# A change to a kernel

A Trainium2 kernel in Tile. Each change is traced through the code before it is run; then its result is given, and at the end why.

## The inputs

The reference program's inputs, by name, type and shape:

~~~text
x: float32 [32, 64, 256]
cond_1024: float32 [32, 256]
L0_cond_W: float32 [256, 512]
L0_cond_b: float32 [256]
L0_cond_alpha: float32 [256]
L0_ffn_W_A: float32 [8, 64, 256]
L0_ffn_W_B: float32 [8, 512, 64]
L0_ffn_W_up: float32 [8, 512, 256]
L0_ffn_W_down: float32 [8, 256, 512]
L1_cond_Wx: float32 [256, 256]
L1_cond_Wh: float32 [256, 256]
L1_cond_b: float32 [256]
L1_ffn_w1: float32 [1024, 256]
L1_ffn_w2: float32 [256, 1024]
~~~

## The kernel

This version passes the check below. Parts that the changes do not touch are left out, as marked.

~~~python
from contextlib import ExitStack
import concourse.bass as bass
import concourse.tile as tile
from concourse import mybir
from concourse._compat import with_exitstack
from concourse.masks import make_identity
F32 = mybir.dt.float32
BF = mybir.dt.bfloat16
I32 = mybir.dt.int32
U32 = mybir.dt.uint32
AF = mybir.ActivationFunctionType
ALU = mybir.AluOpType
AX = mybir.AxisListType
PSUM = bass.MemoryType.PSUM
DRAM = bass.MemoryType.DRAM
SP = mybir.EngineType.SP
P = 128
B, T, D = 32, 64, 256
KC = D // P
TB = 256
NB = B * T // TB
NS = TB // B
TT = TB // P
# ... lines 24 to 42 stand in the diff
HID = 1024
HC = HID // P
EPS = 1e-5
MAGIC = 1.5 * 2.0**23
@with_exitstack
def two_layer_kernel(
    ctx: ExitStack,
    tc: tile.TileContext,
    x_tok: bass.AP,
    x_t: bass.AP,
# ... lines 53 to 66 left out
):
    nc = tc.nc
    const = ctx.enter_context(tc.tile_pool(name="const", bufs=1))
    keep = ctx.enter_context(tc.tile_pool(name="keep", bufs=1))
    blk = ctx.enter_context(tc.tile_pool(name="blk", bufs=3))
    work = ctx.enter_context(tc.tile_pool(name="work", bufs=3))
    small = ctx.enter_context(tc.tile_pool(name="small", bufs=4))
    wts_p = ctx.enter_context(tc.tile_pool(name="wts_p", bufs=WB))
    dram = ctx.enter_context(tc.tile_pool(name="dram", bufs=1, space=DRAM))
    ps_s = ctx.enter_context(tc.tile_pool(name="ps_s", bufs=2, space=PSUM))
    ps_g = ctx.enter_context(tc.tile_pool(name="ps_g", bufs=1, space=PSUM))
    ps_u = ctx.enter_context(tc.tile_pool(name="ps_u", bufs=1, space=PSUM))
    ps_m = ctx.enter_context(tc.tile_pool(name="ps_m", bufs=3, space=PSUM))
    def load(ap, tag, eng=None):
        t = const.tile(list(ap.shape), F32, tag=tag, name=tag)
        (eng or nc.sync).dma_start(out=t, in_=ap)
        return t
    def load_bias(ap, tag):
# ... lines 85 to 113 stand in the diff
    nc.gpsimd.affine_select(
        out=before_f, in_=ones[:, 0:P], pattern=[[1, P]], compare_op=ALU.is_gt,
        fill=0.0, base=0, channel_multiplier=-1,
    )
    before = const.tile([P, P], BF, tag="before", name="before")
    nc.vector.tensor_copy(before, before_f)
    half = const.tile([P, TT, 2], F32, tag="half", name="half")
# ... lines 121 to 157 stand in the diff
        for i in range(3):
            rows = slice(32 * i, 32 * (i + 1))
            nc.vector.tensor_copy(part, t)
            nc.vector.tensor_copy(out3[rows, :], part[rows, :])
# ... lines 162 to 169 stand in the diff
    nc.gpsimd.memset(magic, MAGIC)
    leak1 = const.tile([P, KC], F32, tag="leak1", name="leak1")
# ... lines 172 to 184 stand in the diff
            nc.sync.dma_start(
                out=w_ab[par::2, h * R : (h + 1) * R, 0:WBC].rearrange("q r f -> r q f"),
                in_=w_b[par * R : (par + 1) * R, :, h * WBC : (h + 1) * WBC],
            )
    for kc in range(KC):
        for h in range(2):
            c0 = WBC + kc * P + h * R
            nc.sync.dma_start(
# ... lines 193 to 204 stand in the diff
                nc.tensor.matmul(
# ... lines 206 to 212 stand in the diff
            for kc in range(KC):
                for j in range(G):
                    f = c * P + j * GW
                    nc.tensor.matmul(
                        pst[j * GW : (j + 1) * GW, c, s], w[:, kc, f : f + GW], hp[:, kc, :],
                        start=False, stop=(kc == KC - 1), skip_group_check=True,
                    )
# ... lines 220 to 226 stand in the diff
        s = slice(t * B, (t + 1) * B)
        if t:
            hp = hs[k][:, :, (t - 1) * B : t * B]
        else:
            hp = hs[k - 1][:, :, TB - B : TB] if k else condT
        v = small.tile([P, KC, B], F32, tag="v", name="v")
        nc.vector.tensor_tensor(v, hp, leak, ALU.mult)
        recur(ps1[k], wc, hp, t)
        g = small.tile([P, KC, B], F32, tag="g", name="g")
        nc.scalar.activation(g, ps1[k][:, :, s], AF.Sigmoid)
        gz = small.tile([P, KC, B], F32, tag="gz", name="gz")
        nc.vector.tensor_tensor(gz, g, xT[k][:, :, s], ALU.mult)
        pre = small.tile([P, KC, B], F32, tag="pre", name="pre")
        nc.vector.tensor_tensor(pre, gz, v, ALU.add)
        nc.scalar.activation(hs[k][:, :, s], pre, AF.Tanh)
# ... lines 242 to 275 stand in the diff
            bestf.unsqueeze(2).to_broadcast([P, TT * 2, E]), ALU.is_equal,
        )
# ... lines 278 to 292 stand in the diff
            for u in range(tt):
                nc.tensor.matmul(pr[:, tt, :], ones_b, both[:, u, :], start=False, stop=False)
            nc.tensor.matmul(pr[:, tt, :], before, both[:, tt, :], start=False, stop=True)
        for tt in range(TT):
            nc.vector.tensor_tensor(taken, taken, both[:, tt, :], ALU.add)
        row = small.tile([P, TT, E], F32, tag="row", name="row")
        nc.vector.tensor_tensor(row, pr, ebase.unsqueeze(1).to_broadcast([P, TT, E]), ALU.add)
        mine = small.tile([P, TT * 2, E], F32, tag="mine", name="mine")
        mine4 = mine.rearrange("p (t i) e -> p t i e", t=TT)
        for i in range(2):
            nc.vector.tensor_tensor(mine4[:, :, i, :], sel4[:, :, i, :], row, ALU.mult)
        slot = small.tile([P, TT * 2], I32, tag="slot", name="slot")
        slot_f = small.tile([P, TT * 2], F32, tag="slot_f", name="slot_f")
# ... lines 306 to 316 stand in the diff
            out=xg_rows[:, :],
            out_offset=bass.IndirectOffsetOnAxis(ap=slot, axis=0),
            in_=rows, in_offset=None, bounds_check=E * REG - 1, oob_is_err=True,
        )
        for _, other in scatters + [(k, z) for z in spare]:
            tc.declare_no_dep(s.ins, other.ins, reason="rows of their own")
        for k0, other in fetches:
# ... lines 324 to 330 stand in the diff
            return
# ... lines 332 to 388 stand in the diff
    wab, wue, wde, xg, xgT, ghT, aT, ys = {}, {}, {}, {}, {}, {}, {}, {}
# ... lines 390 to 400 stand in the diff
        f = nc.sync.dma_start(out=xg[i], in_=xg_rows[bass.ds(r_i, P), :])
        for k0, other in scatters:
            if k0 > k:
                tc.declare_no_dep(f.ins, other.ins, reason="a tile that was full before")
        if k < NB - 1:
            for other in behind + spare:
                tc.declare_no_dep(f.ins, other.ins, reason="a tile that was full before")
        fetches.append((k, f))
        wab[i] = wts_p.tile([P, WBC + WAC], F32, tag="wab", name=f"wab{i}")
        nc.sync.dma_start(out=wab[i], in_=w_ab[bass.ds(e_i, 1)].rearrange("o p c -> (o p) c"))
        wue[i] = wts_p.tile([P, KC, F], F32, tag="wue", name=f"wue{i}")
# ... lines 412 to 414 left out
    def t_turn(i):
        pt = ps_m.tile([P, KC, P], F32, tag="m", name="ptx")
# ... lines 417 to 420 left out
    def t_gh(i):
        pt = ps_m.tile([P, P], F32, tag="m", name="pgh")
        for kc in range(KC):
# ... lines 424 to 459 left out
    def t_down(i):
        y = ps_m.tile([P, D], F32, tag="m", name="y")
        for f in range(FC):
            nc.tensor.matmul(
                y, aT[i][:, f, :], wde[i][:, f, :],
                start=(f == 0), stop=(f == FC - 1),
            )
            if f == 1:
                yield
        ys[i] = work.tile([P, D], F32, tag="ys", name=f"ys{i}")
        nc.scalar.activation(ys[i], y, AF.Identity, scale=xg[i][:, D + 1 : D + 2])
        s = nc.gpsimd.indirect_dma_start(
            out=yd_rows[:, :],
            out_offset=bass.IndirectOffsetOnAxis(ap=xg[i][:, D : D + 1].bitcast(I32), axis=0),
            in_=ys[i][:, :], in_offset=None, bounds_check=YROWS - 1, oob_is_err=True,
        )
        for other in stores:
            tc.declare_no_dep(s.ins, other.ins, reason="rows of their own, or read by nobody")
        stores.append(s)
    def tiles():
        loaded = 0
        for j in range(-2, NT + 1):
            while ready[0] < min(j + 3, NT):
                yield None
            while loaded < min(j + 1 + AHEAD, ready[0]):
                t_load(loaded)
                loaded += 1
            if 0 <= j < NT:
                t_g(j)
                yield 0.7
                for _ in t_up(j):
                    yield 0.9
                yield 0.9
# ... lines 493 to 498 stand in the diff
                for _ in t_down(j - 1):
                    yield 0.9
                yield 0.9
    acc, yk = {}, {}
    def fetch(k):
        acc[k] = wts_p.tile([P, TT, D], F32, tag="wab", name=f"acc{k}")
        nc.sync.dma_start(out=acc[k], in_=x_tok[:, k])
        yk[k] = wts_p.tile([P, 2, TT, D], F32, tag="wde", name=f"yk{k}")
        for i in range(2):
            r0 = i * B * T + k * TB
            nc.sync.dma_start(
                out=yk[k][:, i], in_=yd_rows[r0 : r0 + TB, :].rearrange("(t p) d -> p t d", p=P)
            )
    def combine(k):
        for i in range(2):
            nc.vector.tensor_tensor(acc[k], acc[k], yk[k][:, i], ALU.add)
    ps2 = {}
    xn, pre2 = {}, {}
    def x_turn(k):
        xn[k] = work.tile([P, KC, TB], F32, tag="xn", name="xn", bufs=2)
        pt = ps_m.tile([P, KC, TB], F32, tag="m", name="pt")
        for c in range(KC):
            for tt in range(TT):
                nc.tensor.transpose(
                    pt[:, c, tt * P : (tt + 1) * P], acc[k][:, tt, c * P : (c + 1) * P], ident
                )
        nc.scalar.activation(xn[k], pt, AF.Copy)
# ... lines 526 to 533 stand in the diff
        s = slice(t * B, (t + 1) * B)
        if t:
            hp = hs2[k][:, :, (t - 1) * B : t * B]
        else:
            hp = hs2[k - 1][:, :, TB - B : TB] if k else condT
        recur(ps2[k], wh, hp, t)
# ... lines 540 to 547 stand in the diff
        pm = ps_m.tile([P, 1], F32, tag="m", name="pm")
        nc.tensor.matmul(pm, ones[:, 0:P], part, start=True, stop=True)
        s = const.tile([P, 1], F32, tag=f"s_{name}", name=f"s_{name}")
        nc.vector.tensor_scalar(s, pm, 1.0 / (P * n1 * n2), EPS, ALU.mult, ALU.max)
        inv = small.tile([P, 1], F32, tag="inv", name="inv")
        nc.vector.reciprocal(inv, s)
        q = const.tile([P, n1, n2], BF, tag=f"q_{name}", name=f"q_{name}")
        wq[name] = q if name == "w1" else q.rearrange("p k (a d) -> p (k a) d", d=D)
        ws_[name] = s
        yield
        nc.vector.tensor_scalar(src, src, inv, 1.0, ALU.mult, ALU.min)
        yield
        nc.vector.tensor_scalar(src, src, -1.0, MAGIC, ALU.max, ALU.add)
        yield
        nc.vector.tensor_scalar(q, src, -MAGIC, None, ALU.add)
        yield
    def scales(am, s_w, tag):
        n = am.shape[1]
        nc.vector.tensor_scalar(am, am, EPS, None, ALU.max)
        sc = small.tile([P, n], F32, tag=f"qs{tag}", name="qs")
        nc.vector.reciprocal(sc, am)
        nc.vector.tensor_scalar(sc, sc, 127.0, None, ALU.mult)
        dq = small.tile([P, n], F32, tag=f"dq{tag}", name="dq")
        nc.vector.tensor_scalar(dq, am, 1.0 / 127.0, s_w, ALU.mult, ALU.mult)
        return sc, dq
    def integers(r, src, sc, tag):
        n = src.shape[-1]
        nc.scalar.activation(r, src, AF.Identity, bias=magic, scale=sc)
# ... lines 576 to 640 stand in the diff
                pass
    def pull(g, cost):
        while cost > 0:
            c = next(g, None)
            if c is None:
# ... lines 646 to 714 stand in the diff
    xs = i["x"].transpose(1, 0, 2).reshape(B * T, D)
    return {
        "x_tok": xs.reshape(NB, TT, P, D).transpose(2, 0, 1, 3),
        "x_t": xs.reshape(NB, TB, KC, P).transpose(3, 0, 2, 1),
        "cond_t": split(i["cond_1024"].T, KC),
        "w_c": split(i["L0_cond_W"].T, 2 * KC),
        "b_c": i["L0_cond_b"].reshape(1, D),
        "alpha": i["L0_cond_alpha"].reshape(KC, P).T,
        "w_a": split(i["L0_ffn_W_A"].reshape(E * R, D).T, KC),
# ... lines 724 to 732 left out
def kernel(**inputs):
# ... lines 734 to 739 left out
    for name, a in _layouts({k: _np.asarray(v) for k, v in inputs.items()}).items():
        a = _np.ascontiguousarray(a)
        arrays[f"in_{name}_dram"] = a
        args.append(nc.dram_tensor(f"in_{name}_dram", a.shape, F32, kind="ExternalInput").ap())
    args.append(nc.dram_tensor("out_dram", (B * T, D), F32, kind="ExternalOutput").ap())
# ... lines 745 to 749 left out
~~~

## The check

Each version is built for the chip and then run in the instruction-level simulator with its race detector on. The run must end, and the outputs must be finite and agree with the reference within bounds. A version can fail by a data race, a semaphore race, a deadlock, NaN or inf, wrong values, a read of memory that it has not written, or a refusal by the build. The simulator fills memory that was never written with NaN and refuses most reads of bytes that still belong to an earlier tile. Tile gives a tile its slot at its first write; tiles of one tag take their slots in the order in which the code first writes them, while other ready work may be reordered; a deadlock over slots is found when the kernel is built. The race detector takes semaphore waits and drains, with what follows from them, as order. Queue order serves between TensorE's matmuls and transposes, except in the row-tile case below; on another engine it does not order a compute instruction's write after an earlier compute instruction's read, whatever the distance. It also counts as data races, when nothing orders them, two engines on one PSUM bank and 32-partition quadrant, reads included; two matmuls from different row tiles of one tiling mode into one bank and quadrant; and two Pool instructions in which different Q7 cores both read or both write the same 16 partitions, the cores being counted from each operand's start partition. A wait on an engine's compute instruction covers its earlier compute instructions. Most reads of SBUF or PSUM bytes last written under another tensor's name are refused, padding included.

## Change 1, to the kernel above

~~~diff
--- before.py
+++ after.py
@@ -24,19 +24,20 @@
 E, R, F = 8, 64, 512
 FC = F // P
 NTT = NB * TT
-ZR = TB + P
-REG = B * T + P
+JT = B * T // P + 1
+REG = (JT + 1) * P
 NT = (2 * B * T - E) // P + E
 DONE = [max(0, 2 * TB // P * (k + 1) - E + 1) for k in range(NB - 1)] + [NT]
-NS_T = NT - 2 * B * T // P
-ROWS = E * REG + NS_T * P
+ROWS = E * REG
 RW = D + 2
-YROWS = 2 * B * T + (E + NS_T) * P
+YROWS = 2 * B * T + P
 G = 4
 GW = P // G
 WBC = F // 2
 WAC = KC * P
-STEP = 1.6
+STEP = 1.5
+LAG = 5
+WARM = 0.22
 AHEAD = 3
 WB = AHEAD + 2
 XB = AHEAD + 4
@@ -85,29 +86,28 @@
         t = const.tile([3 * 32, D], F32, tag=tag, name=tag)
         nc.vector.memset(t, 0.0)
         for i in range(3):
-            nc.gpsimd.dma_start(out=t[32 * i : 32 * i + 1, :], in_=ap)
+            nc.sync.dma_start(out=t[32 * i : 32 * i + 1, :], in_=ap)
         return t
     xT = {}
     def load_xT(k):
         xT[k] = blk.tile([P, KC, TB], F32, tag="xT", name=f"xT{k}")
         nc.sync.dma_start(out=xT[k], in_=x_t[:, k])
+    warm_in = const.tile([P, 512], BF, tag="warm_in", name="warm_in")
+    nc.vector.memset(warm_in, 0.0)
+    ones = const.tile([P, TB], F32, tag="ones", name="ones")
+    nc.vector.memset(ones, 1.0)
     wc = load(w_c, "wc")
     load_xT(0)
-    condT = load(cond_t, "condT", nc.gpsimd)
-    bc3 = load_bias(b_c, "bc")
-    al = load(alpha, "al", nc.gpsimd)
+    condT = load(cond_t, "condT", nc.scalar)
+    bc1 = load(b_c, "bc1", nc.scalar)
+    al = load(alpha, "al", nc.scalar)
     load_xT(1)
     wa = load(w_a, "wa")
-    wx = load(w_x, "wx")
-    wh = load(w_h, "wh")
-    bh3 = load_bias(b_h, "bh")
-    w1f = load(w1, "wf", nc.gpsimd)
+    bc3 = load_bias(b_c, "bc")
     ident = const.tile([P, P], F32, tag="ident", name="ident")
     make_identity(nc, ident)
     ident_b = const.tile([P, P], BF, tag="identb", name="ident_b")
     nc.vector.tensor_copy(ident_b, ident)
-    ones = const.tile([P, TB], F32, tag="ones", name="ones")
-    nc.gpsimd.memset(ones, 1.0)
     ones_b = const.tile([P, P], BF, tag="onesb", name="ones_b")
     nc.gpsimd.memset(ones_b, 1.0)
     before_f = const.tile([P, P], F32, tag="before_f", name="before_f")
@@ -121,37 +121,20 @@
     nc.gpsimd.memset(half, 0.5)
     eid = const.tile([P, E], F32, tag="eid", name="eid")
     ebase = const.tile([P, E], F32, tag="ebase", name="ebase")
-    tno = const.tile([1, NT], F32, tag="tno", name="tno")
-    tnoP = const.tile([1, NT], F32, tag="tnoP", name="tnoP")
-    given = keep.tile([1, E], F32, tag="given", name="given")
-    base = keep.tile([1, E + 1], F32, tag="base", name="base")
-    cum = keep.tile([1, E + 1], F32, tag="cum", name="cum")
+    jno = const.tile([P, JT, E], F32, tag="jno", name="jno")
+    pno = const.tile([P, 1], F32, tag="pno", name="pno")
+    left = keep.tile([P, JT, E], F32, tag="left", name="left")
     htok = keep.tile([P, NTT, 2, RW], F32, tag="htok", name="htok")
-    zrow = keep.tile([P, E, RW], F32, tag="zrow", name="zrow")
-    zsp = [wts_p.tile([P, RW], F32, tag="xg", name="zsp", bufs=XB) for _ in range(NS_T)]
-    def more_constants():
-        nc.gpsimd.iota(eid, [[1, E]], channel_multiplier=0, allow_small_or_imprecise_dtypes=True)
-        nc.gpsimd.iota(ebase, [[REG, E]], channel_multiplier=0, allow_small_or_imprecise_dtypes=True)
-        nc.gpsimd.iota(tno, [[1, NT]], channel_multiplier=0, allow_small_or_imprecise_dtypes=True)
-        nc.gpsimd.iota(tnoP, [[P, NT]], channel_multiplier=0, allow_small_or_imprecise_dtypes=True)
-        nc.gpsimd.memset(given, 0.0)
-        nc.gpsimd.iota(
-            base, [[REG, E + 1]], channel_multiplier=0, allow_small_or_imprecise_dtypes=True
-        )
-        nc.gpsimd.memset(cum, 0.0)
-        nc.gpsimd.iota(
-            htok[:, :, :, D].bitcast(I32), [[P, NTT], [B * T, 2]], channel_multiplier=1
-        )
-        nc.gpsimd.memset(zrow, 0.0)
-        nc.gpsimd.iota(
-            zrow[:, :, D].bitcast(I32), [[P, E]], base=2 * B * T, channel_multiplier=1
-        )
-        for i, z in enumerate(zsp):
-            nc.gpsimd.memset(z, 0.0)
-            nc.gpsimd.iota(
-                z[:, D : D + 1].bitcast(I32), [[0, 1]], base=2 * B * T + (E + i) * P,
-                channel_multiplier=1,
-            )
+    zrow = keep.tile([P, RW], F32, tag="zrow", name="zrow")
+    free = dict(allow_small_or_imprecise_dtypes=True)
+    nc.gpsimd.iota(eid, [[1, E]], channel_multiplier=0, **free)
+    nc.gpsimd.iota(ebase, [[REG, E]], channel_multiplier=0, **free)
+    nc.gpsimd.iota(htok[:, :, :, D].bitcast(I32), [[P, NTT], [B * T, 2]], channel_multiplier=1)
+    nc.gpsimd.iota(jno, [[1, JT], [0, E]], channel_multiplier=0, **free)
+    nc.gpsimd.iota(pno, [[0, 1]], channel_multiplier=1, **free)
+    nc.gpsimd.memset(left, 1.0)
+    nc.gpsimd.memset(zrow, 0.0)
+    nc.gpsimd.iota(zrow[:, D : D + 1].bitcast(I32), [[0, 1]], base=2 * B * T, channel_multiplier=1)
     def split3(t, tag):
         out3 = const.tile([3 * 32, D], BF, tag=f"{tag}3", name=f"{tag}3")
         part = small.tile([3 * 32, D], BF, tag="part3", name="part3", bufs=1)
@@ -162,8 +145,6 @@
             if i < 2:
                 nc.vector.tensor_tensor(t, t, part, ALU.subtract)
         return out3
-    bc3 = split3(bc3, "bc")
-    bh3 = split3(bh3, "bh")
     ones3 = const.tile([3 * 32, TB], BF, tag="ones3", name="ones3")
     nc.vector.memset(ones3, 1.0)
     magic = const.tile([P, 1], F32, tag="magic", name="magic")
@@ -172,13 +153,8 @@
     nc.vector.tensor_scalar(leak1, al, -1.0, 1.0, ALU.mult, ALU.add)
     leak = const.tile([P, KC, B], F32, tag="leak", name="leak")
     nc.vector.tensor_copy(leak, leak1.unsqueeze(2).to_broadcast([P, KC, B]))
-    more_constants()
     xg_rows = dram.tile([ROWS, RW], F32, tag="xg_rows", name="xg_rows")
     yd_rows = dram.tile([YROWS, D], F32, tag="yd_rows", name="yd_rows")
-    spare = [
-        nc.sync.dma_start(out=xg_rows[E * REG + i * P : E * REG + (i + 1) * P, :], in_=z)
-        for i, z in enumerate(zsp)
-    ]
     w_ab = dram.tile([E, P, WBC + WAC], F32, tag="w_ab", name="w_ab")
     for par in range(2):
         for h in range(2):
@@ -193,12 +169,28 @@
                 out=w_ab[:, :, c0 : c0 + R].rearrange("e p r -> p e r"),
                 in_=wa[:, kc, :].rearrange("p (e r) -> p e r", e=E),
             )
+    spare = [nc.sync.dma_start(out=xg_rows[JT * P : (JT + 1) * P, :], in_=zrow)]
+    wx = load(w_x, "wx")
+    wh = load(w_h, "wh")
+    bh3 = load_bias(b_h, "bh")
+    w1f = load(w1, "w1f")
+    w2f = load(w2.rearrange("p (k a) d -> p k (a d)", k=KC), "w2f")
+    idle = [None]
+    def warm(us):
+        if idle[0] is None:
+            idle[0] = ps_g.tile([P, 2, F], F32, tag="g", name="idle")
+        for _ in range(round(us / WARM)):
+            nc.tensor.matmul(
+                idle[0][:, 0, :], warm_in[:, 0:P], warm_in, start=True, stop=True,
+                skip_group_check=True,
+            )
     hs, hs2 = {}, {}
-    def prefill(pst, w, w0, bias3, src):
+    def prefill(pst, w, w0, bias, src):
+        lhs, rhs = bias
         for c in range(KC):
             cols = slice(c * P, (c + 1) * P)
             nc.tensor.matmul(
-                pst[:, c, :], bias3[:, cols], ones3,
+                pst[:, c, :], lhs[:, cols], rhs,
                 start=(c == 0), stop=False, skip_group_check=True,
             )
             for kc in range(KC):
@@ -206,7 +198,7 @@
                     pst[:, c, :], w[:, w0 + kc, cols], src[:, kc, :],
                     start=False, stop=(kc == KC - 1), skip_group_check=True,
                 )
-                yield 0.55
+                yield 0.4
     def recur(pst, w, hp, t):
         s = slice(t * B, (t + 1) * B)
         for c in range(KC):
@@ -220,7 +212,24 @@
     ps1 = {}
     def pre1(k):
         ps1[k] = ps_s.tile([P, KC, TB], F32, tag="s1", name=f"s1_{k}")
-        yield from prefill(ps1[k], wc, KC, bc3, xT[k])
+        yield from prefill(ps1[k], wc, KC, (bc3, ones3), xT[k])
+    def pre1_first():
+        ps1[0] = ps_s.tile([P, KC, TB], F32, tag="s1", name="s1_0")
+        for s in (slice(0, B), slice(B, TB)):
+            for c in range(KC):
+                cols = slice(c * P, (c + 1) * P)
+                nc.tensor.matmul(
+                    ps1[0][:, c, s], bc1[:, cols], ones[0:1, s],
+                    start=(c == 0 and s.start == 0), stop=False, skip_group_check=True,
+                )
+                for kc in range(KC):
+                    nc.tensor.matmul(
+                        ps1[0][:, c, s], wc[:, KC + kc, cols], xT[0][:, kc, s],
+                        start=False, stop=(kc == KC - 1), skip_group_check=True,
+                    )
+                    if s.start and kc:
+                        yield 0.8
+            yield 0.0
     def step1(k, t):
         if t == 0:
             hs[k] = blk.tile([P, KC, TB], F32, tag="hs", name=f"hs{k}")
@@ -242,34 +251,42 @@
     taken = keep.tile([P, E], BF, tag="taken", name="taken")
     nc.gpsimd.memset(taken, 0.0)
     scatters, fetches, zeros = [], [], []
-    def route(k):
-        sc = small.tile([P, TT, E], F32, tag="sc", name="sc")
-        for tt in range(TT):
-            cols = slice(tt * P, (tt + 1) * P)
-            pg = ps_m.tile([P, E * R], F32, tag="m", name="pg")
-            for kc in range(KC):
-                nc.tensor.matmul(
-                    pg, hs[k][:, kc, cols], wa[:, kc, :],
-                    start=(kc == 0), stop=(kc == KC - 1),
-                )
-                if kc == 0:
-                    yield 0.9
-            sq = work.tile([P, E, R], F32, tag="sq", name="sq", bufs=2)
-            nc.scalar.activation(sq, pg.rearrange("p (e r) -> p e r", e=E), AF.Square)
-            nc.vector.tensor_reduce(sc[:, tt, :], sq, AX.X, ALU.add)
-            yield 0.9
-        top = small.tile([P, TT, E], F32, tag="top", name="top")
-        best = small.tile([P, TT, E], U32, tag="best", name="best")
-        for tt in range(TT):
-            nc.vector.max(top[:, tt, :], sc[:, tt, :])
-            nc.vector.max_index(best[:, tt, :], top[:, tt, :], sc[:, tt, :])
+    sc, top, best = {}, {}, {}
+    def score(k, tt):
+        if tt == 0:
+            sc[k] = small.tile([P, TT, E], F32, tag="sc", name="sc")
+            top[k] = small.tile([P, TT, E], F32, tag="top", name="top")
+            best[k] = small.tile([P, TT, E], U32, tag="best", name="best")
+        cols = slice(tt * P, (tt + 1) * P)
+        pg = ps_m.tile([P, E * R], F32, tag="m", name="pg")
+        for kc in range(KC):
+            nc.tensor.matmul(
+                pg, hs[k][:, kc, cols], wa[:, kc, :],
+                start=(kc == 0), stop=(kc == KC - 1),
+            )
+            if kc == 0:
+                yield 0.86
+        sq = work.tile([P, E, R], F32, tag="sq", name="sq", bufs=2)
+        nc.scalar.activation(sq, pg.rearrange("p (e r) -> p e r", e=E), AF.Square)
+        nc.vector.tensor_reduce(sc[k][:, tt, :], sq, AX.X, ALU.add)
+        nc.vector.max(top[k][:, tt, :], sc[k][:, tt, :])
+        nc.vector.max_index(best[k][:, tt, :], top[k][:, tt, :], sc[k][:, tt, :])
+        yield 0.86
+        pt = ps_m.tile([P, D], F32, tag="m", name="pth")
+        for c in range(KC):
+            nc.tensor.transpose(pt[:, c * P : (c + 1) * P], hs[k][:, c, cols], ident)
+        nc.scalar.activation(
+            htok[:, k * TT + tt, :, 0:D], pt.unsqueeze(1).to_broadcast([P, 2, D]), AF.Copy
+        )
+        yield 0.35
+    def place(k):
         root = small.tile([P, TT, 2], F32, tag="root", name="root")
-        nc.gpsimd.tensor_tensor(root, top[:, :, 0:2], half, ALU.pow)
+        nc.gpsimd.tensor_tensor(root, top[k][:, :, 0:2], half, ALU.pow)
         dif = small.tile([P, TT, 2], F32, tag="dif", name="dif")
         for i in range(2):
             nc.gpsimd.tensor_tensor(dif[:, :, i], root[:, :, i], root[:, :, 1 - i], ALU.subtract)
         bestf = small.tile([P, TT * 2], F32, tag="bestf", name="bestf")
-        nc.vector.tensor_copy(bestf.rearrange("p (t i) -> p t i", t=TT), best[:, :, 0:2])
+        nc.vector.tensor_copy(bestf.rearrange("p (t i) -> p t i", t=TT), best[k][:, :, 0:2])
         sel = small.tile([P, TT * 2, E], F32, tag="sel", name="sel")
         nc.vector.tensor_tensor(
             sel, eid.unsqueeze(1).to_broadcast([P, TT * 2, E]),
@@ -278,15 +295,7 @@
         both = small.tile([P, TT, E], BF, tag="both", name="both")
         sel4 = sel.rearrange("p (t i) e -> p t i e", t=TT)
         nc.vector.tensor_tensor(both, sel4[:, :, 0, :], sel4[:, :, 1, :], ALU.add)
-        for tt in range(TT):
-            cols = slice(tt * P, (tt + 1) * P)
-            pt = ps_m.tile([P, D], F32, tag="m", name="pth")
-            for c in range(KC):
-                nc.tensor.transpose(pt[:, c * P : (c + 1) * P], hs[k][:, c, cols], ident)
-            nc.scalar.activation(
-                htok[:, k * TT + tt, :, 0:D], pt.unsqueeze(1).to_broadcast([P, 2, D]), AF.Copy
-            )
-            yield 0.8
+        yield 0.0
         pr = ps_m.tile([P, TT, E], F32, tag="m", name="prk")
         for tt in range(TT):
             nc.tensor.matmul(pr[:, tt, :], ones_b, taken, start=True, stop=False)
@@ -306,11 +315,12 @@
         nc.vector.tensor_reduce(slot_f, mine, AX.X, ALU.add)
         nc.vector.tensor_copy(slot, slot_f)
         nc.scalar.activation(htok[:, k * TT : (k + 1) * TT, :, D + 1], dif, AF.Sigmoid)
-        yield 0.8
         for tt in range(TT):
             for i in range(2):
                 j = tt * 2 + i
                 scatter(k, htok[:, k * TT + tt, i, :], slot[:, j : j + 1])
+        yield 0.3
+        make_table(k)
         yield 0.1
     def scatter(k, rows, slot):
         s = nc.gpsimd.indirect_dma_start(
@@ -324,7 +334,8 @@
             if k0 < k:
                 tc.declare_no_dep(s.ins, other.ins, reason="tiles that were full before")
         scatters.append((k, s))
-    tables, first, ready = {}, [], [0]
+    tables, first, ready, since, now = {}, [], [0], [], [0]
+    behind = []
     def make_table(k):
         m = DONE[k] - ready[0]
         if not m:
@@ -332,57 +343,48 @@
         pc = ps_m.tile([P, E], F32, tag="m", name="pc")
         nc.tensor.matmul(pc, ones_b, taken, start=True, stop=True)
         last = k == NB - 1
-        te = small.tile([1, E], F32, tag="te", name="te")
+        if last:
+            write_zeros(pc)
+        te = small.tile([P, E], F32, tag="te", name="te")
         up = 0.5 - 0.5 / P
-        nc.vector.tensor_scalar(te, pc[0:1, :], 1.0 / P, up if last else -up, ALU.mult, ALU.add)
+        nc.vector.tensor_scalar(te, pc, 1.0 / P, up if last else -up, ALU.mult, ALU.add)
         nc.vector.tensor_scalar(te, te, MAGIC, -MAGIC, ALU.add, ALU.add)
-        nc.vector.tensor_tensor(te, te, given, ALU.subtract)
-        nc.vector.tensor_tensor_scan(cum[:, 1:], ones[0:1, 0:E], te, 0.0, ALU.mult, ALU.add)
-        step = small.tile([1, E], F32, tag="step", name="step")
-        nc.vector.tensor_tensor(step, base[:, 1:], base[:, 0:E], ALU.subtract)
-        nc.vector.scalar_tensor_tensor(step, te, -float(P), step, ALU.mult, ALU.add)
-        past = small.tile([1, m, E], F32, tag="past", name="past")
-        nc.vector.tensor_tensor(
-            past, cum[:, 1:].unsqueeze(1).to_broadcast([1, m, E]),
-            tno[:, 0:m].unsqueeze(2).to_broadcast([1, m, E]), ALU.is_le,
+        av = small.tile([P, JT, E], F32, tag="av", name="av", bufs=2)
+        nc.vector.tensor_tensor(av, jno, te.unsqueeze(1).to_broadcast([P, JT, E]), ALU.is_lt)
+        nc.vector.tensor_tensor(av, av, left, ALU.mult)
+        nth = small.tile([P, JT * E], F32, tag="nth", name="nth", bufs=2)
+        avf = av.rearrange("p j e -> p (j e)")
+        nc.vector.tensor_tensor_scan(nth, ones[:, 0 : JT * E], avf, 0.0, ALU.mult, ALU.add)
+        past = small.tile([P, JT * E], F32, tag="past", name="past", bufs=2)
+        nc.vector.tensor_scalar(past, nth, pno, None, ALU.is_le)
+        at = small.tile([P, 1], F32, tag="at", name="at")
+        nc.vector.tensor_reduce(at, past, AX.X, ALU.add)
+        j = small.tile([P, 1], F32, tag="j", name="j")
+        nc.vector.tensor_scalar(j, at, 1.0 / E, -0.5 + 0.5 / E, ALU.mult, ALU.add)
+        nc.vector.tensor_scalar(j, j, MAGIC, -MAGIC, ALU.add, ALU.add)
+        tab = small.tile([P, 2], F32, tag="tab", name="tab")
+        nc.vector.scalar_tensor_tensor(tab[:, 0:1], j, -float(E), at, ALU.mult, ALU.add)
+        nc.vector.tensor_scalar(j, j, float(P), None, ALU.mult)
+        nc.vector.scalar_tensor_tensor(
+            tab[:, 1:2], tab[:, 0:1], float(REG), j, ALU.mult, ALU.add
         )
-        tab = small.tile([1, 2, m], F32, tag="tab", name="tab")
-        nc.vector.tensor_reduce(tab[:, 0, :], past, AX.X, ALU.add)
-        nc.vector.tensor_tensor(past, past, step.unsqueeze(1).to_broadcast([1, m, E]), ALU.mult)
-        nc.vector.tensor_reduce(tab[:, 1, :], past, AX.X, ALU.add)
-        nc.vector.scalar_tensor_tensor(
-            tab[:, 1, :], tnoP[:, 0:m], base[:, 0:1], tab[:, 1, :], ALU.add, ALU.add
-        )
-        nc.vector.tensor_scalar(tab[:, 0, :], tab[:, 0, :], float(E - 1), None, ALU.min)
-        tables[k] = keep.tile([1, 2, m], I32, tag=f"table{k}", name=f"table{k}")
+        tables[k] = keep.tile([P, 2], I32, tag=f"table{k}", name=f"table{k}")
         nc.vector.tensor_copy(tables[k], tab)
-        if k == NB - 2:
-            zslot = small.tile([1, E], I32, tag="zslot", name="zslot", bufs=1)
-            nc.vector.tensor_tensor(zslot, pc[0:1, :], ebase[0:1, :], ALU.add)
-            zeros.extend(range(E))
-            zeros.append(zslot)
         if not last:
-            nc.vector.tensor_scalar(cum, cum, float(m), None, ALU.min)
-            used = small.tile([1, E], F32, tag="used", name="used")
-            nc.vector.tensor_tensor(used, cum[:, 1:], cum[:, 0:E], ALU.subtract)
-            nc.vector.tensor_tensor(given, given, used, ALU.add)
-            nc.vector.scalar_tensor_tensor(
-                base[:, 0:E], used, float(P), base[:, 0:E], ALU.mult, ALU.add
-            )
+            nc.vector.scalar_tensor_tensor(avf, nth, float(m), avf, ALU.is_le, ALU.mult)
+            nc.vector.tensor_tensor(left, left, av, ALU.subtract)
         first.extend((k, j) for j in range(m))
+        since.extend([now[0]] * m)
         ready[0] = DONE[k]
-    behind = []
-    def write_zeros(n):
-        for _ in range(min(n, len(zeros) - 1)):
-            e = zeros.pop(0)
+    def write_zeros(counts):
+        zslot = small.tile([1, E], I32, tag="zslot", name="zslot", bufs=1)
+        nc.vector.tensor_tensor(zslot, counts[0:1, :], ebase[0:1, :], ALU.add)
+        for e in range(E):
             r_e = nc.values_load(
-                zeros[-1][0:1, e : e + 1], [SP], min_val=e * REG, max_val=e * REG + B * T - TB,
-                skip_runtime_bounds_check_because="a count of at most the tokens before",
-            )
-            z = nc.sync.dma_start(
-                out=xg_rows[bass.ds(r_e, ZR), :].rearrange("(q p) d -> p q d", p=P),
-                in_=zrow[:, e, :].unsqueeze(1).to_broadcast([P, ZR // P, RW]),
-            )
+                zslot[0:1, e : e + 1], [SP], min_val=e * REG, max_val=e * REG + B * T,
+                skip_runtime_bounds_check_because="a count of at most all tokens",
+            )
+            z = nc.sync.dma_start(out=xg_rows[bass.ds(r_e, P), :], in_=zrow)
             for other in [x for _, x in scatters + fetches] + behind + spare:
                 tc.declare_no_dep(z.ins, other.ins, reason="rows nobody had so far")
             behind.append(z)
@@ -390,11 +392,11 @@
     def t_load(i):
         k, j = first[i]
         e_i = nc.values_load(
-            tables[k][0:1, 0, j : j + 1], [SP], min_val=0, max_val=E - 1,
-            skip_runtime_bounds_check_because="held to E - 1 when the table is made",
+            tables[k][j : j + 1, 0:1], [SP], min_val=0, max_val=E - 1,
+            skip_runtime_bounds_check_because="a remainder of a division by E",
         )
         r_i = nc.values_load(
-            tables[k][0:1, 1, j : j + 1], [SP], min_val=0, max_val=ROWS - P,
+            tables[k][j : j + 1, 1:2], [SP], min_val=0, max_val=ROWS - P,
             skip_runtime_bounds_check_because="tiles start in a region or in the spare one",
         )
         xg[i] = wts_p.tile([P, RW], F32, tag="xg", name=f"xg{i}", bufs=XB)
@@ -493,6 +495,8 @@
             if 0 <= j + 1 < NT:
                 t_gh(j + 1)
             if j + 2 < NT:
+                while now[0] < since[j + 2] + LAG:
+                    yield None
                 t_turn(j + 2)
             yield 0.9
             if 0 <= j - 1:
@@ -526,8 +530,38 @@
     def x_mm(k, i):
         if i == 0:
             ps2[k] = ps_s.tile([P, KC, TB], F32, tag="s1", name=f"s2_{k}")
-            pre2[k] = prefill(ps2[k], wx, 0, bh3, xn[k])
+            pre2[k] = prefill(ps2[k], wx, 0, (bh3, ones3), xn[k])
         next(pre2[k], None)
+    def x_first():
+        xn[0] = work.tile([P, KC, TB], F32, tag="xn", name="xn", bufs=2)
+        ps2[0] = ps_s.tile([P, KC, TB], F32, tag="s1", name="s2_0")
+        def turn(tt):
+            s = slice(tt * P, (tt + 1) * P)
+            pt = ps_m.tile([P, KC, P], F32, tag="m", name="pt")
+            for c in range(KC):
+                nc.tensor.transpose(pt[:, c, :], acc[0][:, tt, c * P : (c + 1) * P], ident)
+            nc.scalar.activation(xn[0][:, :, s], pt, AF.Copy)
+        def mm(s):
+            for c in range(KC):
+                cols = slice(c * P, (c + 1) * P)
+                nc.tensor.matmul(
+                    ps2[0][:, c, s], bh3[:, cols], ones3[:, s],
+                    start=(c == 0 and s.start == 0), stop=False, skip_group_check=True,
+                )
+                for kc in range(KC):
+                    nc.tensor.matmul(
+                        ps2[0][:, c, s], wx[:, kc, cols], xn[0][:, kc, s],
+                        start=False, stop=(kc == KC - 1), skip_group_check=True,
+                    )
+        turn(0)
+        warm(0.44)
+        mm(slice(0, B))
+        yield
+        mm(slice(B, P))
+        yield
+        turn(1)
+        yield
+        mm(slice(P, TB))
     def step2(k, t):
         if t == 0:
             hs2[k] = blk.tile([P, KC, TB], F32, tag="hs", name=f"hs2_{k}")
@@ -540,8 +574,6 @@
         nc.scalar.activation(hs2[k][:, :, s], ps2[k][:, :, s], AF.Tanh)
     wq, ws_ = {}, {}
     def quant_w(name, src):
-        if src is None:
-            src = load(w2.rearrange("p (k a) d -> p k (a d)", k=KC), "wf", nc.gpsimd)
         n1, n2 = src.shape[1], src.shape[2]
         part = small.tile([P, 1], F32, tag="part", name="part")
         nc.vector.tensor_reduce(part, src, AX.XY, ALU.add, apply_absolute_value=True)
@@ -576,65 +608,65 @@
         q = work.tile([P, n], BF, tag=f"q{tag}", name="q", bufs=2)
         nc.vector.tensor_scalar(q, r, -MAGIC, 127.0, ALU.add, ALU.min)
         return q
-    h1, dq1, q1, q1T, q2, dq2, am2, q2T = {}, {}, {}, {}, {}, {}, {}, {}
-    def a_in(k):
-        ph = ps_m.tile([P, TT, D], F32, tag="m", name="ph")
-        for tt in range(TT):
-            for c in range(KC):
-                nc.tensor.transpose(
-                    ph[:, tt, c * P : (c + 1) * P], hs2[k][:, c, tt * P : (tt + 1) * P], ident
+    h1, dq1, q1, q1T, q2, dq2, q2T = {}, {}, {}, {}, {}, {}, {}
+    def half_of(u):
+        return u // TT, u % TT
+    def a_in(u):
+        k, tt = half_of(u)
+        ph = ps_m.tile([P, D], F32, tag="m", name="ph")
+        for c in range(KC):
+            nc.tensor.transpose(
+                ph[:, c * P : (c + 1) * P], hs2[k][:, c, tt * P : (tt + 1) * P], ident
+            )
+        am = small.tile([P, 1], F32, tag="ama", name="am")
+        nc.vector.tensor_reduce(am, ph, AX.X, ALU.max, apply_absolute_value=True)
+        sc, dq1[u] = scales(am, ws_["w1"], "a")
+        r = work.tile([P, D], F32, tag="ra", name="r", bufs=2)
+        q1[u] = integers(r, ph, sc, "a")
+    def a_turn(u):
+        pt = ps_m.tile([P, KC, P], BF, tag="m", name="ptb")
+        for c in range(KC):
+            nc.tensor.transpose(pt[:, c, :], q1[u][:, c * P : (c + 1) * P], ident_b)
+        q1T[u] = work.tile([P, KC, P], BF, tag="qTa", name="qT", bufs=2)
+        nc.vector.tensor_scalar(q1T[u], pt, -128.0, None, ALU.max)
+    am2 = {}
+    def a_mm(u):
+        h1[u] = wts_p.tile([P, HID], F32, tag="wue", name="h1")
+        am2[u] = small.tile([P, HID // 512], F32, tag="amb", name="am")
+        pm = ps_g.tile([P, HID // 512, 512], F32, tag="g", name="pm1")
+        for o in range(HID // 512):
+            cols = slice(o * 512, (o + 1) * 512)
+            for kc in range(KC):
+                nc.tensor.matmul(
+                    pm[:, o, :], q1T[u][:, kc, :], wq["w1"][:, kc, cols],
+                    start=(kc == 0), stop=(kc == KC - 1),
                 )
-        am = small.tile([P, TT], F32, tag="ama", name="am")
-        nc.vector.tensor_reduce(am, ph, AX.X, ALU.max, apply_absolute_value=True)
-        sc, dq1[k] = scales(am, ws_["w1"], "a")
-        r = work.tile([P, TT, D], F32, tag="ra", name="r", bufs=1)
-        q1[k] = [integers(r[:, tt], ph[:, tt], sc[:, tt : tt + 1], "a") for tt in range(TT)]
-    def a_turn(k):
-        pt = ps_m.tile([P, TT, KC, P], BF, tag="m", name="ptb")
-        for tt in range(TT):
-            for c in range(KC):
-                nc.tensor.transpose(pt[:, tt, c, :], q1[k][tt][:, c * P : (c + 1) * P], ident_b)
-        q1T[k] = work.tile([P, TT, KC, P], BF, tag="qTa", name="qT", bufs=2)
-        nc.vector.tensor_scalar(q1T[k], pt, -128.0, None, ALU.max)
-    def a_mm(k, tt, o):
-        if o == 0:
-            h1[k, tt] = wts_p.tile([P, HID], F32, tag="wue", name="h1")
-            pm1[0] = ps_g.tile([P, HID // 512, 512], F32, tag="g", name="pm1")
-        cols = slice(o * 512, (o + 1) * 512)
-        for kc in range(KC):
-            nc.tensor.matmul(
-                pm1[0][:, o, :], q1T[k][:, tt, kc, :], wq["w1"][:, kc, cols],
-                start=(kc == 0), stop=(kc == KC - 1),
-            )
-        nc.scalar.activation(
-            h1[k, tt][:, cols], pm1[0][:, o, :], AF.Gelu, scale=dq1[k][:, tt : tt + 1]
-        )
-    pm1 = [None]
-    def b_max(k, tt):
-        am2[k, tt] = small.tile([P, 1], F32, tag="amb", name="am")
-        nc.vector.tensor_reduce(
-            am2[k, tt], h1[k, tt], AX.X, ALU.max, apply_absolute_value=True
-        )
-    def b_int(k, tt):
-        sc, dq2[k, tt] = scales(am2[k, tt], ws_["w2"], "b")
-        q2[k, tt] = integers(h1[k, tt], h1[k, tt], sc, "b")
-    def b_turn(k, tt):
+            nc.scalar.activation(h1[u][:, cols], pm[:, o, :], AF.Gelu, scale=dq1[u])
+            nc.vector.tensor_reduce(
+                am2[u][:, o : o + 1], h1[u][:, cols], AX.X, ALU.max, apply_absolute_value=True
+            )
+    def b_int(u):
+        am = small.tile([P, 1], F32, tag="amc", name="am")
+        nc.vector.tensor_tensor(am, am2[u][:, 0:1], am2[u][:, 1:2], ALU.max)
+        sc, dq2[u] = scales(am, ws_["w2"], "b")
+        q2[u] = integers(h1[u], h1[u], sc, "b")
+    def b_turn(u):
         pt = ps_m.tile([P, HC, P], BF, tag="m", name="ptb")
         for c in range(HC):
-            nc.tensor.transpose(pt[:, c, :], q2[k, tt][:, c * P : (c + 1) * P], ident_b)
-        q2T[k, tt] = work.tile([P, HC, P], BF, tag="qTb", name="qT", bufs=2)
-        nc.vector.tensor_scalar(q2T[k, tt], pt, -128.0, None, ALU.max)
-    def b_mm(k, tt):
+            nc.tensor.transpose(pt[:, c, :], q2[u][:, c * P : (c + 1) * P], ident_b)
+        q2T[u] = work.tile([P, HC, P], BF, tag="qTb", name="qT", bufs=2)
+        nc.vector.tensor_scalar(q2T[u], pt, -128.0, None, ALU.max)
+    def b_mm(u):
+        k, tt = half_of(u)
         po = ps_u.tile([P, D], F32, tag="u", name="po")
         for c in range(HC):
             nc.tensor.matmul(
-                po, q2T[k, tt][:, c, :], wq["w2"][:, c, :],
+                po, q2T[u][:, c, :], wq["w2"][:, c, :],
                 start=(c == 0), stop=(c == HC - 1),
             )
         o = work.tile([P, D], F32, tag="o", name="o")
-        nc.vector.scalar_tensor_tensor(o, po, dq2[k, tt], acc[k][:, tt, :], ALU.mult, ALU.add)
-        r0 = k * TB + tt * P
-        nc.sync.dma_start(out=out[r0 : r0 + P, :], in_=o)
+        nc.vector.scalar_tensor_tensor(o, po, dq2[u], acc[k][:, tt, :], ALU.mult, ALU.add)
+        nc.sync.dma_start(out=out[u * P : (u + 1) * P, :], in_=o)
     def run(*gens):
         for g in gens:
             for _ in g:
@@ -646,69 +678,111 @@
                 break
             cost -= c
         return cost
-    tile_s = tiles()
-    run(pre1(0))
-    for k in range(NB + 1):
-        if k + 2 < NB:
-            load_xT(k + 2)
-        routing = route(k - 1) if k else None
-        ahead = pre1(k + 1) if k + 1 < NB else iter(())
-        t = 0
-        while t < NS if k < NB else routing:
-            left = STEP
-            if k < NB:
-                step1(k, t)
-            if routing:
-                left = pull(routing, 0.8)
-                if left > 0:
-                    make_table(k - 1)
-                    routing = None
-                left += STEP - 0.8
-            write_zeros(2)
-            if t % 2:
-                left -= 0.5 - pull(ahead, 0.5)
-            pull(tile_s, left)
-            t += 1
-        if routing:
-            run(routing)
-            make_table(k - 1)
-        if k == NB - 1:
-            write_zeros(E)
-    def slowly(*gens):
-        for g in gens:
-            for _ in g:
-                for _ in range(8):
-                    yield
-    quants = slowly(quant_w("w1", w1f), quant_w("w2", None))
-    for _ in tile_s:
-        next(quants, None)
-    run(quants)
-    BESIDE = [
-        [(b_int, -2, 1), (a_in, -1)],
-        [(b_turn, -2, 0), (x_turn, 1)],
-        [(a_turn, -1), (b_mm, -2, 0)],
-        [(a_mm, -1, 0, 0), (b_turn, -2, 1), (x_mm, 1, 0)],
-        [(a_mm, -1, 0, 1), (x_mm, 1, 1)],
-        [(a_mm, -1, 1, 0), (b_mm, -2, 1), (b_max, -1, 0)],
-        [(a_mm, -1, 1, 1), (x_mm, 1, 2), (b_int, -1, 0)],
-        [(x_mm, 1, 3), (b_max, -1, 1), (combine, 2)],
-    ]
-    fetch(0)
-    fetch(1)
-    combine(0)
-    x_turn(0)
-    for i in range(2 * KC):
-        x_mm(0, i)
-    combine(1)
-    for k in range(NB + 2):
-        if k + 2 < NB:
-            fetch(k + 2)
-        for t in range(NS):
-            if k < NB:
+    def issue():
+        nonlocal bc3, bh3
+        tile_s = tiles()
+        pre_a = pre1_first()
+        warm(3.3)
+        next(pre_a)
+        for k in range(NB + 1):
+            if k + 2 < NB:
+                load_xT(k + 2)
+            ahead = pre1(k + 1) if k + 1 < NB else iter(())
+            placing = place(k - 1) if k else iter(())
+            for t in range(NS if k < NB else 5):
+                if k < NB:
+                    step1(k, t)
+                now[0] += 1
+                if t == 0:
+                    routing = score(k - 1, 1) if k else iter(())
+                if t == 2:
+                    run(routing)
+                    next(placing, None)
+                if t == 4 and k < NB:
+                    routing = score(k, 0)
+                left = pull(pre_a, STEP)
+                if t in (3, 4):
+                    next(placing, None)
+                    left -= 0.2
+                if k == 0 and t == 0:
+                    bc3 = split3(bc3, "bc")
+                if k == 0 and t == 6:
+                    bh3 = split3(bh3, "bh")
+                if k or t:
+                    left -= 0.4 - pull(ahead, 0.4)
+                left = pull(routing, left)
+                left = pull(tile_s, left)
+                if left > 0.2 and ready[0] < 9:
+                    warm(left - 0.2)
+            run(placing)
+            run(ahead)
+        def slowly(*gens):
+            for g in gens:
+                for _ in g:
+                    for _ in range(8):
+                        yield
+        quants = slowly(quant_w("w1", w1f), quant_w("w2", w2f))
+        now[0] += LAG
+        for _ in tile_s:
+            now[0] += 1
+            next(quants, None)
+        run(quants)
+        U = [[], []]
+        U[0] = [
+            [(b_mm, -3), (a_in, -1)],
+            [(x_mm, 1, 0), (b_int, -2)],
+            [(a_turn, -1), (x_mm, 1, 1)],
+            [(a_mm, -1), (b_turn, -2)],
+        ]
+        U[1] = [
+            [(b_mm, -3), (a_in, -1)],
+            [(x_mm, 1, 2), (combine, 2), (b_int, -2)],
+            [(a_turn, -1), (x_mm, 1, 3)],
+            [(a_mm, -1), (b_turn, -2), (x_turn, 2)],
+        ]
+        fetch(0)
+        fetch(1)
+        warm(9.0)
+        combine(0)
+        first_x = x_first()
+        next(first_x)
+        combine(1)
+        for k in range(NB):
+            if k + 2 < NB:
+                fetch(k + 2)
+            for t in range(NS):
                 step2(k, t)
-            for what, off, *rest in BESIDE[t]:
-                if 0 <= k + off < NB:
-                    what(k + off, *rest)
+                if k == 0 and t < 3:
+                    next(first_x, None)
+                if k == 0 and t == 3:
+                    x_turn(1)
+                if k == 0 and t > 3:
+                    x_mm(1, t - 4)
+                u = k * TT + t // 4
+                for what, off, *rest in U[u % 2][t % 4]:
+                    if what in (x_mm, combine, x_turn):
+                        if k + off < NB and (k or what is not x_mm):
+                            what(k + off, *rest)
+                    elif u + off >= 0:
+                        what(u + off)
+        u = NB * TT
+        a_in(u - 1)
+        b_mm(u - 3)
+        b_int(u - 2)
+        warm(1.3)
+        a_turn(u - 1)
+        warm(0.44)
+        a_mm(u - 1)
+        b_turn(u - 2)
+        warm(0.66)
+        b_mm(u - 2)
+        b_int(u - 1)
+        warm(2.64)
+        b_turn(u - 1)
+        warm(0.66)
+        b_mm(u - 1)
+    with tc.manual_schedule(engines={mybir.EngineType.PE}):
+        issue()
 def _layouts(i):
     def split(a, n):
         return a.reshape(n, P, *a.shape[1:]).swapaxes(0, 1)
~~~

### Trace

1. Hunks, in order.
 - Constants: REG becomes (JT+1)*P, ROWS drops its extra blocks, YROWS shrinks to 2*B*T + P; LAG and WARM are new.
 - Loads: queues move to sync/scalar; `warm_in`, `bc1` are new.
 - Routing constants: `jno`, `pno`, `left`, and one `zrow` of [P, RW] replace `tno`, `base`, `cum`, `given` and the per-expert `zrow`.
 - `spare` is now one DMA into region 0's last tile; `warm` and `idle` are new, on pool `ps_g`, tag `g`.
 - `prefill` takes a pair; `pre1_first` is new.
 - `route` is split into `score` and `place`; `make_table` and `write_zeros` are rewritten.
 - `t_load` reads the table by partition; `tiles` gets a LAG wait.
 - `x_first` is new; the feed-forward stage works on half blocks `u`; `a_mm` makes `pm` on tag `g`.
 - The drive loop becomes `issue()` under `manual_schedule` for TensorE.

2. Constants and spare. JT = 2048/128 + 1 = 17, REG = 18*128 = 2304, ROWS = 18432. An expert has at most 2048 tokens, so the zeros written at its count end at 2176 at most. The spare rows are `JT * P : (JT + 1) * P`, 2176 to 2304. They do not meet scatters or zeros of region 0.

3. Is the table arithmetic right? `at` counts entries of `nth` at or below the partition number, so it is the index of the p-th free tile. `j` is at/8 − 0.4375 rounded: at = 8q gives q − 0.4375, at = 8q+7 gives q + 0.4375, both q. If nothing is left, at = 136, so j = 17, e = 0, row 2176: the spare tile. For the last table, `up` = 0.496 makes a ceiling; otherwise a floor. NT = 4088//128 + 8 = 39 partitions at most are read, under 128. `nth <= m` keeps the first m tiles, and `left` loses those. `ones[:, 0 : JT * E]` is 136 of 256 columns. This closes.

4. Zeros. `write_zeros(pc)` runs in the last table, after all scatters have been traced; its rows start at the final count. The undeclared last-table fetches keep their dependency on it, since `if k < NB - 1:` guards the declaration. Full-tile fetches and scatters touch other rows. Closed.

5. Do the padding stores collide in `yd_rows`? `zrow[:, D : D + 1]` now holds 4096 + p for every expert and for the spare tile, where the old code gave E + NS_T separate blocks. Two experts' last tiles can therefore both write row 4096, and `t_down` declares `tc.declare_no_dep(s.ins, other.ins, ...)` between stores. The `ys` tag has three slots, which orders store i+3 after store i, but neighbours i and i+1 are not ordered. The Trainium skill's DMA page states that two DMAs on one queue or engine are not ordered. Nobody reads these rows, so values are safe, yet a data race at run time is possible where the detector resolves the scattered rows. Kept as a candidate, met only in the simulator.

6. `pre1_first`. With s = 0:32, c = 0 the matmul has start=True and clears the bank's bits; every later first write has start=False onto clear bits. Columns 0:32 of both c are complete before `yield 0.0`, then `step1(0, 0)` uses them. The rest (32:256) yields 0.8 at kc = 1 for each c; `pull(pre_a, STEP)` with 1.5 takes both in the t = 0 turn, before `step1(0, 1)`. `bc1` is [1, D] with `ones[0:1, s]`, both fp32 at partition 0. Closed.

7. `bc3` and `bh3`. `pre1(1)` is first pulled at k = 0, t = 1, after `bc3 = split3(bc3, "bc")` at t = 0; the generator body reads the cell only when pulled. `bh3` is split at t = 6, long before `x_first`. Closed by `nonlocal bc3, bh3`.

8. `x_first`. Calls: before the loop (columns 0:32), t = 0 (32:128), t = 1 (turn), t = 2 (128:256). `step2(0, 4)` needs column 128, written at t = 2. `x_turn(1)` at t = 3, `x_mm(1, 0..3)` at t = 4 to 7. Closed.

9. PSUM space. `ps_s`: 2 slots of 2*256*4 = 2 KiB, 2 banks. `ps_g`: [P, 2, 512] fp32 is 4 KiB, 2 banks, one slot. `ps_u`: 1. `ps_m`: 3. Total 8 of 8. So `idle` has no bank of its own: it is a tile of tag `g` in the single slot.

10. Who holds that slot, and until when? `if idle[0] is None: idle[0] = ps_g.tile([P, 2, F], F32, tag="g", name="idle")` makes the tile once. Its first write is in `warm(3.3)`, round(3.3/0.22) = 15 matmuls, the first TensorE work of `issue()`. No printed line sets `idle[0]` back to None, and the left-out lines carry no change, so they cannot know the name. Later uses of the same tile: the in-loop `warm(left - 0.2)`, `warm(9.0)` after the tile phase (41 matmuls), `warm(0.44)` in `x_first`, then `warm(1.3)`, `warm(0.44)`, `warm(0.66)`, `warm(2.64)`, `warm(0.66)` at the end.

11. Who else needs it? `pm = ps_g.tile([P, HID // 512, 512], F32, tag="g", name="pm1")` in `a_mm`, first called for u = 0 at k = 0, t = 7 through `(a_mm, -1)`: t = 7 has u = 1, u − 1 = 0. `t_g` and `t_up` are left out, so their use of `g` is not argued from.

12. Follow the slot. A tile is released after all its accessors. The last accessor of `idle` is the final `warm(0.66)`, just before `b_mm(u - 1)`. The `pm` of `a_mm(0)` takes the slot at its first write, which must wait for the release, with bufs=1. That first write is a TensorE matmul, and TensorE is under `tc.manual_schedule(engines={mybir.EngineType.PE})`, so its instructions keep code order: `a_mm(0)` stands before the final `warm` calls. So `a_mm(0)` waits for the release of `idle`, the release waits for the last `warm`, and that `warm` stands behind `a_mm(0)` in TensorE order.

13. Could scheduling freedom break it? Even without the manual order, the final `warm` matmuls would have to be hoisted before the first `pm`; the manual order excludes that. Could `idle` be treated as dead after its first burst? It is a plain tile written by each later call, so each call is an accessor. The cycle holds on every schedule and needs no data.

14. Remaining places. `h1` on tag `wue` [P, HID] fp32 is 4 KiB, as `[P, KC, F]`. The `am2`, `amc` columns are written by both `o` trips before `b_int`. `tables[k][j : j + 1, 0:1]` is written in all partitions by `tensor_copy`. No earlier fault appears.

15. Weighing. The slot cycle on tag `g` is certain and is found while the kernel is being built; the shared padding rows of step 5 could matter only in a later simulation. The forecast is a deadlock over the single `ps_g` slot, held by `idle` while `pm1` waits for it.

Verdict before the run: it deadlocks (chance of passing: 17 in 100).

### Result

The version deadlocked.

~~~text
DeadlockException: Deadlock detected!
Tile g_1613 (needed by I-1614, InstMatmult from kernel.py::438) is waiting for a slot of tag 'g' (without tag= or offset=, a tile's tag is its name) of pool 'ps_g' (bufs=1); all of that tag's slots are held by idle_177.
Tile xT7_1886 (needed by I-1887, InstDMACopy from kernel.py::94) is waiting for a slot of tag 'xT' of pool 'blk' (bufs=3); all of that tag's slots are held by xT4_781, xT5_1123, xT6_1487.
If the tiles on a line above must be live at the same time, raise bufs= for their tag or give some of them another tag.
  line 819, in kernel: with _tile.TileContext(nc) as tc:
~~~

## Trying a fix

Steps 10 and 12 found the fault: idle_177 holds the single slot of tag 'g' in 'ps_g'. The waiter is g_1613, first written by I-1614 at line 438, likely in the left-out tile code, rather than pm1. The xT7_1886 line, with xT4_781, xT5_1123 and xT6_1487 held, likely follows from the stopped TensorE.

~~~diff
--- before.py
+++ after.py
@@ -176,11 +176,12 @@
     w1f = load(w1, "w1f")
     w2f = load(w2.rearrange("p (k a) d -> p k (a d)", k=KC), "w2f")
-    idle = [None]
     def warm(us):
-        if idle[0] is None:
-            idle[0] = ps_g.tile([P, 2, F], F32, tag="g", name="idle")
-        for _ in range(round(us / WARM)):
+        n = round(us / WARM)
+        if n < 1:
+            return
+        idle = ps_g.tile([P, 2, F], F32, tag="g", name="idle")
+        for _ in range(n):
             nc.tensor.matmul(
-                idle[0][:, 0, :], warm_in[:, 0:P], warm_in, start=True, stop=True,
+                idle[:, 0, :], warm_in[:, 0:P], warm_in, start=True, stop=True,
                 skip_group_check=True,
             )
~~~

Each burst now owns a tile that ends with its last matmul, so the slot returns before the next user, and an empty burst makes none. PSUM stays at 8 banks. In-loop bursts follow only a `yield None` or an ended generator, after `t_up`, so the gate tile's readers are likely all traced by then. What remains is a hidden fault: the padding stores of step 5 now share rows, and the race detector may count them. Chance of passing: 66 in 100.

The patched version failed with a data race.

~~~text
RaceCondition: Single-core race (core 0)
WRITE(yd_rows_149) without proper synchronization with prior op WRITE(yd_rows_149) that updates DMASW2_49 to 128, but this WRITE only waited on DMASW2_49 >= 112. Both are SDMA packets (numbered per (queue, engine) ring, over the whole run, in the order their producers registered them): prior is packet #58 on SWDGE queue 0 (qPoolDynamic) engine 15; current is packet #59 on SWDGE queue 0 (qPoolDynamic) engine 8: different SDMA engines of one queue, and nothing but a waited semaphore orders packets across engines. Remedy: wait the earlier DMA's semaphore before issuing the later one, or keep ever [cut]
[cut]
~~~

### A second try, on top of the first

The deadlock is gone, and the fault of step 5 that it hid shows. The message, cut, has two unordered writes of yd_rows_149: packets #58 and #59 on SWDGE engines 15 and 8, the wait stopping at 112 of 128. The change cut YROWS to one padding block and gave the single `zrow` index 4096 + p, so the partial last tiles of all experts and every spare tile store padding row p to one row. `t_down` declares its stores independent. Padding is met only in tiles of the last table, from DONE[6] = 21 to 38. A repair must give each such tile its own block. Per-expert zero rows would not part spare tiles, which share row 2176; `t_down` knows i, so the index is shifted there, and `zrow` and the overlap stay.

~~~diff
--- before.py
+++ after.py
@@ -31,5 +31,5 @@
 ROWS = E * REG
 RW = D + 2
-YROWS = 2 * B * T + P
+YROWS = 2 * B * T + (NT - DONE[NB - 2]) * P
 G = 4
 GW = P // G
@@ -472,7 +472,18 @@
         ys[i] = work.tile([P, D], F32, tag="ys", name=f"ys{i}")
         nc.scalar.activation(ys[i], y, AF.Identity, scale=xg[i][:, D + 1 : D + 2])
+        to = xg[i][:, D : D + 1].bitcast(I32)
+        if i > DONE[NB - 2]:
+            row_f = small.tile([P, 1], F32, tag="row_f", name="row_f")
+            nc.vector.tensor_copy(row_f, to)
+            pad = small.tile([P, 1], F32, tag="pad", name="pad")
+            nc.vector.tensor_scalar(
+                pad, row_f, 2 * B * T - 0.5, float((i - DONE[NB - 2]) * P), ALU.is_gt, ALU.mult
+            )
+            row_i = small.tile([P, 1], I32, tag="row_i", name="row_i")
+            nc.vector.tensor_tensor(row_i, row_f, pad, ALU.add)
+            to = row_i[:, 0:1]
         s = nc.gpsimd.indirect_dma_start(
             out=yd_rows[:, :],
-            out_offset=bass.IndirectOffsetOnAxis(ap=xg[i][:, D : D + 1].bitcast(I32), axis=0),
+            out_offset=bass.IndirectOffsetOnAxis(ap=to, axis=0),
             in_=ys[i][:, :], in_offset=None, bounds_check=YROWS - 1, oob_is_err=True,
         )
~~~

Token rows stay below 4096 and are unshifted; padding of tile i goes to block i - 21, so the 18 tiles meet nowhere. The largest row is 4096 + 17 * 128 + 127 = 6399, which is YROWS - 1, and such integers are exact in fp32. Three narrow tags are added to `small`, a small space risk. An operand form the build dislikes, or a further race in the rewritten table or feed-forward stage, could still fail the run. Chance of passing: 77 in 100.

The patched version passed the check.

The run confirms that the two patches together pass; the first alone failed with the data race, the second was not run alone, and the patched version was not run on a chip. Both faults are cured: each burst's tile ends with it, and padding rows no longer meet. A burst now waits for the release of the slot's previous tile, and Vector work is added. The smaller `YROWS` is given up altogether: it was 6016 before the change, the change made it 4224, and the patch makes it 6400. The second try's "A repair must give each such tile its own block" is too strict: ordering the stores that share rows would also end the race. The placing of `g_1613` and of the in-loop bursts guessed at left-out lines.

## Why change 1 failed

The deciding rule is that a tile keeps its slot until all its accessors are done, while the next tile of a one-slot tag takes it at its first write. With TensorE in code order, a waiter that stands before the holder's last matmul never starts. First-write allocation comes from the stated check, and release after all accessors is how Tile releases tiles. Before the change, no warming tile existed to hold that slot.

The second rule, as the message puts it, is that nothing orders writes of DMA packets across engines except a waited semaphore. The Trainium skill's DMA page gives the same ordering. `declare_no_dep` between two stores is therefore sound only where their rows are disjoint or something else orders them. The older padding blocks, one per expert and one per spare tile, kept them so. Because nobody reads the shared rows, this race could not change the output values.

On a chip. The build stops while the instructions are being ordered, so no program exists and nothing reaches a chip.

The trace in hindsight. The forecast of a deadlock was right. Steps 10 and 12 decided it. Step 15's "while `pm1` waits for it" is false: the message names `g_1613`, and `a_mm(0)` would have met the same block only later. Step 11 set `t_g` and `t_up` aside as left out, and the waiter's first write likely lies there. Step 14 is wrong in a detail that changes nothing: the `o` trips write only `am2`, and `b_int` itself makes and writes the `amc` column. Step 5's candidate was real. Its race stayed hidden while the build failed, and it showed in the simulator once the slot was freed. The patched version still declares the stores independent of each other and gives their padding separate rows.

To carry over. When a change adds a tile created once and written throughout a kernel, check that its tag has at least one further slot, which the other tiles of that tag first written between its first and last write can take in turn, above all where an engine's order is fixed by hand. When a change merges rows that several transfers write, even rows that nobody reads, check every declaration of independence that rested on those rows being apart.
